# Attention products rewritten: plain-fp32 block-diagonal scores and values in place of the split q/k operands

A Trainium2 kernel in raw Bass, reviewed for correctness before it was run.

## The reference

~~~python
import numpy as np
import jax
import jax.numpy as jnp
def _softmax(x, axis=-1):
    return jax.nn.softmax(x, axis=axis)
def _gelu(x):
    return jax.nn.gelu(x, approximate=True)
def _silu(x):
    return jax.nn.silu(x)
def _sigmoid(x):
    return jax.nn.sigmoid(x)
def _layernorm(x, axis=-1, eps=1e-05):
    m = jnp.mean(x, axis=axis, keepdims=True)
    v = jnp.var(x, axis=axis, keepdims=True)
    return (x - m) / jnp.sqrt(v + eps)
def _scatter_add(tgt, idx, src, axis=0):
    return tgt.at[idx].add(src)
def _segment_sum(src, seg, n):
    return jax.ops.segment_sum(src, seg, n)
kernel_name = 'mk_adj_resnorm_d2_adj_r2_57f39b'
def setup_inputs(seed: int=0):
    np.random.seed(seed)
    _w = jnp.asarray
    def _rec_inputs():
        import jax
        import jax.numpy as jnp
        _gk = jax.random.key(seed)
        x = -0.000125 + 0.9999 * jax.random.normal(jax.random.fold_in(_gk, 1), (128, 64, 512), jnp.float32)
        _a = jax.random.bernoulli(jax.random.fold_in(_gk, 2), 0.125, (64, 64))
        adj = _a.astype(jnp.int32)
        return (x, adj)
    x, adj = _rec_inputs()
    def _L0_gnn_setup():
        import jax, jax.numpy as jnp
        import numpy as np
        B, N, E, H = (64, 256, 512, 16)
        DH = E // H
        key = jax.random.key(seed)
        ks = jax.random.split(key, 5)
        x = jax.random.normal(ks[0], (B, N, E), dtype=jnp.float32)
        Wqkv = jax.random.normal(ks[1], (E, 3 * E), dtype=jnp.float32) * 0.02
        bqkv = jnp.zeros((3 * E,), dtype=jnp.float32)
        Wproj = jax.random.normal(ks[2], (E, E), dtype=jnp.float32) * 0.02
        bproj = jnp.zeros((E,), dtype=jnp.float32)
        adj = jax.random.randint(ks[3], (N, N), 0, 2, dtype=jnp.int32)
        return {'x': x, 'Wqkv': Wqkv, 'bqkv': bqkv, 'Wproj': Wproj, 'bproj': bproj, 'adj': adj}
    _L0_gnn_all = _L0_gnn_setup()
    _L0_gnn_in = {k: v for k, v in _L0_gnn_all.items() if k in ('Wqkv', 'bqkv', 'Wproj', 'bproj')}
    del _L0_gnn_all
    def _L1_gnn_setup():
        import jax, jax.numpy as jnp
        import numpy as np
        B, N, E, H = (64, 256, 512, 16)
        DH = E // H
        key = jax.random.key(seed)
        ks = jax.random.split(key, 5)
        x = jax.random.normal(ks[0], (B, N, E), dtype=jnp.float32)
        Wqkv = jax.random.normal(ks[1], (E, 3 * E), dtype=jnp.float32) * 0.02
        bqkv = jnp.zeros((3 * E,), dtype=jnp.float32)
        Wproj = jax.random.normal(ks[2], (E, E), dtype=jnp.float32) * 0.02
        bproj = jnp.zeros((E,), dtype=jnp.float32)
        adj = jax.random.randint(ks[3], (N, N), 0, 2, dtype=jnp.int32)
        return {'x': x, 'Wqkv': Wqkv, 'bqkv': bqkv, 'Wproj': Wproj, 'bproj': bproj, 'adj': adj}
    _L1_gnn_all = _L1_gnn_setup()
    _L1_gnn_in = {k: v for k, v in _L1_gnn_all.items() if k in ('Wqkv', 'bqkv', 'Wproj', 'bproj')}
    del _L1_gnn_all
    return {'x': x, 'adj': adj, 'L0_gnn_Wqkv': _L0_gnn_in['Wqkv'], 'L0_gnn_bqkv': _L0_gnn_in['bqkv'], 'L0_gnn_Wproj': _L0_gnn_in['Wproj'], 'L0_gnn_bproj': _L0_gnn_in['bproj'], 'L1_gnn_Wqkv': _L1_gnn_in['Wqkv'], 'L1_gnn_bqkv': _L1_gnn_in['bqkv'], 'L1_gnn_Wproj': _L1_gnn_in['Wproj'], 'L1_gnn_bproj': _L1_gnn_in['bproj']}
def reference(x, adj, L0_gnn_Wqkv, L0_gnn_bqkv, L0_gnn_Wproj, L0_gnn_bproj, L1_gnn_Wqkv, L1_gnn_bqkv, L1_gnn_Wproj, L1_gnn_bproj):
    import jax
    import jax.numpy as jnp
    def _L0_gnn_ref(x, Wqkv, bqkv, Wproj, bproj, adj):
        import jax, jax.numpy as jnp
        import numpy as np
        B, N, E, H = (64, 256, 512, 16)
        DH = E // H
        b, n, e = x.shape
        h, dh = (H, e // H)
        qkv = (x @ Wqkv + bqkv).reshape(b, n, 3, h, dh)
        qkv = jnp.transpose(qkv, (2, 0, 3, 1, 4))
        q, k, v = (qkv[0], qkv[1], qkv[2])
        mask = adj + jnp.eye(n, dtype=adj.dtype) > 0
        scale = 1.0 / jnp.sqrt(jnp.asarray(dh, dtype=x.dtype))
        scores = jnp.einsum('bhnd,bhmd->bhnm', q, k) * scale
        scores = jnp.where(mask[None, None], scores, jnp.finfo(scores.dtype).min)
        attn = jax.nn.softmax(scores, axis=-1)
        y = jnp.einsum('bhnm,bhmd->bhnd', attn, v)
        y = jnp.transpose(y, (0, 2, 1, 3)).reshape(b, n, e)
        return y @ Wproj + bproj
    def _L1_gnn_ref(x, Wqkv, bqkv, Wproj, bproj, adj):
        import jax, jax.numpy as jnp
        import numpy as np
        B, N, E, H = (64, 256, 512, 16)
        DH = E // H
        b, n, e = x.shape
        h, dh = (H, e // H)
        qkv = (x @ Wqkv + bqkv).reshape(b, n, 3, h, dh)
        qkv = jnp.transpose(qkv, (2, 0, 3, 1, 4))
        q, k, v = (qkv[0], qkv[1], qkv[2])
        mask = adj + jnp.eye(n, dtype=adj.dtype) > 0
        scale = 1.0 / jnp.sqrt(jnp.asarray(dh, dtype=x.dtype))
        scores = jnp.einsum('bhnd,bhmd->bhnm', q, k) * scale
        scores = jnp.where(mask[None, None], scores, jnp.finfo(scores.dtype).min)
        attn = jax.nn.softmax(scores, axis=-1)
        y = jnp.einsum('bhnm,bhmd->bhnd', attn, v)
        y = jnp.transpose(y, (0, 2, 1, 3)).reshape(b, n, e)
        return y @ Wproj + bproj
    x = _layernorm(x + _L0_gnn_ref(x, L0_gnn_Wqkv, L0_gnn_bqkv, L0_gnn_Wproj, L0_gnn_bproj, adj), axis=-1)
    x = _layernorm(x + _L1_gnn_ref(x, L1_gnn_Wqkv, L1_gnn_bqkv, L1_gnn_Wproj, L1_gnn_bproj, adj), axis=-1)
    return x
_drawn_inputs = setup_inputs
def setup_inputs(seed=0):
    import zlib
    import numpy as np
    out = dict(_drawn_inputs(seed))
    spreads = {'L0_gnn_bqkv': (0.0, 0.1),
     'L0_gnn_bproj': (0.0, 0.1),
     'L1_gnn_bqkv': (0.0, 0.1),
     'L1_gnn_bproj': (0.0, 0.1)}
    factors = {}
    for name, (base, spread) in spreads.items():
        noise = np.random.default_rng([zlib.crc32(name.encode()), seed]).standard_normal(out[name].shape)
        drawn = base * np.exp(spread * noise) if base else spread * noise
        out[name] = jnp.asarray(drawn.astype(out[name].dtype))
    for name, factor in factors.items():
        out[name] = (out[name] * factor).astype(out[name].dtype)
    return out
~~~

## The kernel before

This version passed the check below.

~~~python
from contextlib import ExitStack
import concourse.bass as bass
import concourse.mybir as mybir
F32 = mybir.dt.float32
F32R = mybir.dt.float32r
I32 = mybir.dt.int32
ALU = mybir.AluOpType
ACT = mybir.ActivationFunctionType
AX_X = mybir.AxisListType.X
P = 128
NODES = 64
E = 512
HEADS = 16
DH = E // HEADS
TOKENS = 128 * NODES
GROUP = 512
STAGES = TOKENS // GROUP
PAIRS = GROUP // P
KT = E // P
BLK = 4
WCOLS = 4 * E
V0, PROJ0 = 2 * E, 3 * E
PARTS = WCOLS // E
LAYER_PAIRS = STAGES * PAIRS
ALL_PAIRS = 2 * LAYER_PAIRS
BEFORE, FIRST, REFRESH_QK, REFRESH_V, REFRESH_PROJ, LAST = -1, 0, STAGES - 2, STAGES - 1, STAGES, 2 * STAGES - 1
REFRESHED = {(REFRESH_QK, 2): 0, (REFRESH_QK, 3): 1, (REFRESH_V, 0): 2}
LOADED = {(REFRESH_QK, 3): 1, (REFRESH_V, 0): 2, (REFRESH_V, 1): 3}
EPS = 1e-5
MASKED = -3.0e38
SCALE = float(DH) ** -0.5
UNITS = 12
LANES = 3
def build(nc, x, adj, weights, out):
    ctx = ExitStack()
    with ctx:
        def sb(name, shape, dt=F32):
            return ctx.enter_context(nc.sbuf_tensor(name, shape, dt))
        def sem(name):
            return ctx.enter_context(nc.semaphore(name))
        hidden = nc.dram_tensor("hidden", [TOKENS, E], F32).ap()
        w_hi = sb("w_hi", [P, KT, WCOLS], F32R)
        w_lo = sb("w_lo", [P, KT, WCOLS], F32R)
        w_raw = sb("w_raw", [P, KT, E])
        bias_qkv = sb("bias_qkv", [P, 2, 12])
        bias_v_wide = sb("bias_v_wide", [P, KT, P])
        bias_out = sb("bias_out", [P, E])
        x_in = sb("x_in", [P, PAIRS, E])
        x_res = sb("x_res", [P, 2, PAIRS, E])
        xT_hi = sb("xT_hi", [P, KT, GROUP], F32R)
        xT_lo = sb("xT_lo", [P, KT, GROUP], F32R)
        qkT = sb("qkT", [P, 2, 8, GROUP])
        w_raw_kv = qkT[:, 1].rearrange("p (i kt) t -> p i kt t", i=2)
        q_hi = sb("q_hi", [P, BLK, 2, P], F32R)
        q_lo = sb("q_lo", [P, BLK, 2, P], F32R)
        k_hi = sb("k_hi", [P, BLK, 2, 4, NODES], F32R)
        k_lo = sb("k_lo", [P, BLK, 2, 4, NODES], F32R)
        v_sel = sb("v_sel", [P, 2, PAIRS, 2, E // 2])
        probs = sb("probs", [P, 2, HEADS * NODES])
        probsT = sb("probsT", [P, 2 * GROUP])
        yT_hi = sb("yT_hi", [P, 2, 2 * P], F32R)
        yT_lo = sb("yT_lo", [P, 2, 2 * P], F32R)
        row_max = sb("row_max", [P, HEADS])
        row_sum = sb("row_sum", [P, HEADS])
        row_inv = sb("row_inv", [P, HEADS])
        stats = sb("stats", [P, 6])
        mean_var = sb("mean_var", [P, 2, 2])
        var_eps = sb("var_eps", [P, 1])
        rstd = sb("rstd", [P, 2])
        minus_half = sb("minus_half", [P, 1])
        epsilon = sb("epsilon", [P, 1])
        ident = sb("ident", [P, P])
        eye = sb("eye", [P, NODES])
        adj_in = sb("adj_in", [P, NODES], I32)
        mask = sb("mask", [P, NODES])
        acc = ctx.enter_context(nc.psum_tensor("acc", [P, 4, 512], F32))
        att = ctx.enter_context(nc.psum_tensor("att", [P, 4, 512], F32))
        adj_loaded = sem("adj_loaded")
        x_loaded = sem("x_loaded")
        w_loaded = [sem(f"w_loaded{part}") for part in range(PARTS)]
        bias_loaded = sem("bias_loaded")
        bproj_loaded = sem("bproj_loaded")
        stored = [sem(f"stored{b}") for b in range(PAIRS)]
        store_begun = sem("store_begun")
        bias_mixed = sem("bias_mixed")
        xT_ready = sem("xT_ready")
        unit_ready = [sem(f"unit_ready{i}") for i in range(LANES)]
        scores_ready = sem("scores_ready")
        probsT_ready = sem("probsT_ready")
        yT_ready = sem("yT_ready")
        proj_ready = sem("proj_ready")
        attend_begun = sem("attend_begun")
        w_hi_done = sem("w_hi_done")
        xT_hi_done = sem("xT_hi_done")
        unit_saved = [sem(f"unit_saved{i}") for i in range(LANES)]
        exp_done = sem("exp_done")
        probsT_saved = sem("probsT_saved")
        yT_hi_done = sem("yT_hi_done")
        operands_hi_done = sem("operands_hi_done")
        setup = sem("setup")
        wide_done = sem("wide_done")
        w_lo_done = sem("w_lo_done")
        bias_out_done = sem("bias_out_done")
        xT_lo_done = sem("xT_lo_done")
        masked_done = sem("masked_done")
        max_done = sem("max_done")
        shifted_done = sem("shifted_done")
        sum_done = sem("sum_done")
        inv_done = sem("inv_done")
        probs_done = sem("probs_done")
        yT_lo_done = sem("yT_lo_done")
        operands_lo_done = sem("operands_lo_done")
        residual_done = sem("residual_done")
        stats_done = sem("stats_done")
        mean_var_done = sem("mean_var_done")
        aggregate_begun = sem("aggregate_begun")
        normed_done = sem("normed_done")
        zeroed = sem("zeroed")
        operands_zeroed = sem("operands_zeroed")
        consts_done = sem("consts_done")
        x_res_done = sem("x_res_done")
        var_eps_done = sem("var_eps_done")
        rstd_done = sem("rstd_done")
        block = ctx.enter_context(nc.Block())
        def unit_place(u):
            return u % LANES, u // LANES
        def operand_places(q, k, par, p):
            tok = slice(P * p, P * (p + 1))
            yield (q[:].rearrange("p c b (g t) -> p c (b g) t", g=2)[:, :, 0:4:3, :],
                   qkT[:, par, 0:BLK, tok].rearrange("p c (b t) -> p c b t", b=2))
            for a in range(4):
                rows = slice(DH * a, DH * (a + 1))
                yield k[rows, :, :, a, :], qkT[rows, par, BLK:2 * BLK, tok].rearrange("p c (b t) -> p c b t", b=2)
        def stages(eng, stage):
            def alone(k):
                stage(PAIRS * k, k % 2, int(k >= STAGES), k)
            def loop(k, end, layer):
                with eng.Fori(PAIRS * k, PAIRS * (end - 2) + 1, 2 * PAIRS) as n:
                    stage(n, 1, layer, None)
                    stage(n + PAIRS, 0, layer, None)
            alone(0)
            loop(1, STAGES - 3, 0)
            for k in range(STAGES - 3, STAGES + 1):
                alone(k)
            loop(STAGES + 1, 2 * STAGES - 3, 1)
            for k in range(2 * STAGES - 3, 2 * STAGES):
                alone(k)
        def part_columns(part):
            return slice(E * part, E * (part + 1))
        def raw_weights(layer, part):
            return w_raw_kv[:, part - 1] if layer == 0 and part in (1, 2) else w_raw[:]
        @block.sync
        def _(sp):
            def rows_of(tensor, first_pair, pairs):
                return tensor.rearrange("(t p) e -> p t e", p=P)[:, bass.ds(first_pair, pairs), :]
            def load_weights(layer, part):
                wqkv, _, wproj, _ = weights[layer]
                src = wproj if part == 3 else wqkv[:, part_columns(part)]
                sp.dma_start(raw_weights(layer, part), src.rearrange("(kt p) c -> p kt c", p=P)).then_inc(w_loaded[part], 16)
            def load_bproj(layer):
                sp.dma_start(bias_out[:], weights[layer][3].partition_broadcast(P)).then_inc(bproj_loaded, 16)
            def store(pair, layer, q, par):
                sp.dma_start(rows_of(out if layer else hidden, pair - layer * LAYER_PAIRS, 1),
                             x_res[:, par, q:q + 1, :]).then_inc(stored[q], 16)
            for b in (2, 3):
                sp.sem_inc(stored[b], 16)
            sp.dma_start(x_in[:], rows_of(x, 0, PAIRS)).then_inc(x_loaded, 16)
            load_weights(0, 0)
            for layer in range(2):
                sp.dma_start(bias_qkv[:, layer, :], weights[layer][1]).then_inc(bias_loaded, 16)
            load_weights(0, 1)
            for half in range(2):
                sp.dma_start(adj_in[NODES * half:NODES * (half + 1), :], adj).then_inc(adj_loaded, 16)
            load_weights(0, 2)
            load_bproj(0)
            sp.wait_ge(w_lo_done, 1)
            load_weights(0, 3)
            sp.wait_ge(xT_ready, PAIRS)
            sp.wait_ge(x_res_done, PAIRS)
            sp.dma_start(x_in[:], rows_of(x, PAIRS, PAIRS)).then_inc(x_loaded, 16)
            sp.wait_ge(w_lo_done, PARTS)
            sp.wait_ge(bias_mixed, 1)
            load_weights(1, 0)
            def stage(n, par, layer, k):
                for p in range(PAIRS):
                    if (k, p) in LOADED:
                        part = LOADED[k, p]
                        sp.wait_ge(w_lo_done, PARTS + part)
                        load_weights(1, part)
                    q = (p + 2) % 4
                    if not (k == FIRST and p < 2):
                        sp.wait_ge(normed_done, n + p - 1).then_inc(store_begun, 1)
                        if k != FIRST:
                            sp.wait_ge(stored[q], 4 * n)
                        store(n + p - 2, 0 if k == REFRESH_PROJ and p < 2 else layer, q, par if p > 1 else 1 - par)
                    if p == 2 and k not in (LAST - 1, LAST):
                        sp.wait_ge(xT_ready, n + 2 * PAIRS)
                        sp.wait_ge(x_res_done, n + 2 * PAIRS)
                        if k in (REFRESH_QK, REFRESH_V):
                            for b in range(PAIRS):
                                sp.wait_ge(stored[b], 16 * 2 + 16 * (b // 2))
                            sp.dma_start(x_in[:], rows_of(hidden, n + 2 * PAIRS - LAYER_PAIRS, PAIRS)).then_inc(x_loaded, 16)
                        elif layer:
                            if k == REFRESH_PROJ:
                                for b in range(PAIRS):
                                    sp.wait_ge(stored[b], 16 * STAGES + 16 * (b // 2))
                            sp.dma_start(x_in[:], rows_of(hidden, n + 2 * PAIRS - LAYER_PAIRS, PAIRS)).then_inc(x_loaded, 16)
                        else:
                            sp.dma_start(x_in[:], rows_of(x, n + 2 * PAIRS, PAIRS)).then_inc(x_loaded, 16)
                    if (k, p) == (REFRESH_QK, 3):
                        sp.wait_ge(x_res_done, LAYER_PAIRS)
                        load_bproj(1)
            stages(sp, stage)
            for pair in (ALL_PAIRS - 2, ALL_PAIRS - 1):
                sp.wait_ge(normed_done, pair + 1)
                sp.wait_ge(stored[pair % 4], 4 * ALL_PAIRS)
                store(pair, 1, pair % 4, 1)
            for b in range(PAIRS):
                sp.wait_ge(stored[b], 2 * 16 * STAGES + 16 * (b // 2))
        @block.tensor
        def _(pe):
            def transpose_x(n, k):
                pe.wait_ge(x_loaded, 4 * n + 16)
                for ft in range(KT):
                    if k == BEFORE:
                        pass
                    elif ft < LANES:
                        pe.wait_ge(unit_saved[ft], n)
                    elif k == FIRST:
                        pe.wait_ge(bias_out_done, 1)
                    else:
                        pe.wait_ge(residual_done, n - PAIRS - 1)
                    for t in range(PAIRS):
                        last = nc.tensor.transpose(acc[:, ft, P * t:P * (t + 1)],
                                                   x_in[:, t, P * ft:P * (ft + 1)], ident[:])
                    last.then_inc(xT_ready, 1)
            def unit(u, n, fresh=None):
                lane, turn = unit_place(u)
                if fresh is not None and u % 4 == 0:
                    pe.wait_ge(w_lo_done, PARTS * fresh + u // 4 + 1)
                if turn == 0:
                    pe.wait_ge(xT_lo_done, n + PAIRS)
                else:
                    pe.wait_ge(unit_saved[lane], n + turn)
                for kt in range(KT):
                    for i, (w, xt) in enumerate(((w_hi, xT_hi), (w_hi, xT_lo), (w_lo, xT_hi))):
                        if u < 8:
                            fixed, moving = w[:, kt, P * u:P * (u + 1)], xt[:, kt, :]
                        else:
                            fixed, moving = xt[:, kt, P * (u - 8):P * (u - 7)], w[:, kt, V0:PROJ0]
                        last = nc.tensor.matmul(acc[:, lane, :], fixed, moving,
                                                start=(kt == 0 and i == 0), stop=(kt == KT - 1 and i == 2))
                last.then_inc(unit_ready[lane], 1)
            def scores(n, p):
                pe.wait_ge(operands_lo_done, n + p + 1)
                for blk in range(BLK):
                    cols = slice(256 * (blk % 2), 256 * (blk % 2 + 1))
                    for b in range(2):
                        for i, (q, k) in enumerate(((q_hi, k_hi), (q_hi, k_lo), (q_lo, k_hi))):
                            last = nc.tensor.matmul(att[:, blk // 2, cols], q[:, blk, b, :],
                                                    k[:, blk, b, :, :].rearrange("p a m -> p (a m)"),
                                                    start=(b == 0 and i == 0), stop=(b == 1 and i == 2))
                last.then_inc(scores_ready, 1)
            def transpose_probs(n, p):
                pe.wait_ge(probs_done, n + p)
                for t in range(8):
                    last = nc.tensor.transpose(att[:, 2 + t // 4, P * (t % 4):P * (t % 4 + 1)],
                                               probs[:, (p + 1) % 2, P * t:P * (t + 1)], ident[:])
                last.then_inc(probsT_ready, 1)
            def attend(n, p, par, drained):
                q = (p + 3) % 4
                vpar = par if p else 1 - par
                if drained:
                    pe.wait_ge(masked_done, n + p + 1)
                if p == 1:
                    for i in range(LANES):
                        pe.wait_ge(unit_saved[i], n + PAIRS)
                pe.wait_ge(probsT_saved, n + p).then_inc(attend_begun, 1)
                for a in range(4):
                    for j in range(2):
                        for s in range(2):
                            rows = slice(NODES * s, NODES * (s + 1))
                            for b in range(2):
                                last = nc.tensor.matmul(
                                    att[DH * a:DH * (a + 1), s, P * j + NODES * b:P * j + NODES * (b + 1)],
                                    v_sel[rows, vpar, q, b, P * j + DH * a:P * j + DH * (a + 1)],
                                    probsT[rows, P * (2 * a + j) + NODES * b:P * (2 * a + j) + NODES * (b + 1)],
                                    start=True, stop=True)
                last.then_inc(yT_ready, 1)
            def project(n, p, k):
                if (k, p) == (FIRST, 1):
                    pe.wait_ge(w_lo_done, PARTS)
                if (k, p) == (REFRESH_PROJ, 1):
                    pe.wait_ge(w_lo_done, 2 * PARTS)
                pe.wait_ge(yT_lo_done, n + p)
                if not (k == FIRST and p == 1):
                    pe.wait_ge(residual_done, n + p - 1)
                for blk in range(BLK):
                    for i, (w, yt) in enumerate(((w_hi, yT_hi), (w_lo, yT_hi), (w_hi, yT_lo))):
                        last = nc.tensor.matmul(acc[:, 3, :], yt[:, blk % 2, P * (blk // 2):P * (blk // 2 + 1)],
                                                w[:, blk, PROJ0:WCOLS],
                                                start=(blk == 0 and i == 0), stop=(blk == BLK - 1 and i == 2))
                last.then_inc(proj_ready, 1)
            def mix_bias(layer, bank):
                pe.wait_ge(wide_done, layer + 1)
                pe.wait_ge(w_loaded[3], 16 * (layer + 1))
                for kt in range(KT):
                    last = nc.tensor.matmul(bank, bias_v_wide[:, kt, :], w_raw[:, kt, :],
                                            start=(kt == 0), stop=(kt == KT - 1))
                last.then_inc(bias_mixed, 1)
            pe.wait_ge(consts_done, 5)
            transpose_x(0, BEFORE)
            for u in range(UNITS):
                unit(u, 0, fresh=0)
                if u == 7:
                    mix_bias(0, acc[:, 3, :])
            def stage(n, par, layer, k):
                fresh = 1 if k == REFRESH_V else None
                if k != LAST:
                    transpose_x(n + PAIRS, k)
                for p in range(PAIRS):
                    before = not (k == FIRST and p == 0)
                    scores(n, p)
                    if k != LAST:
                        unit(3 * p, n + PAIRS, fresh)
                    if before:
                        if (k, p) == (REFRESH_V, 2):
                            pe.wait_ge(bias_out_done, 2)
                        transpose_probs(n, p)
                    if k != LAST:
                        unit(3 * p + 1, n + PAIRS, fresh)
                    if before:
                        attend(n, p, par, True)
                    if (k, p) == (REFRESH_V, 1):
                        mix_bias(1, att[:, 2, :])
                    if k != LAST:
                        unit(3 * p + 2, n + PAIRS, fresh)
                    if before:
                        project(n, p, k)
            stages(pe, stage)
            transpose_probs(ALL_PAIRS, 0)
            attend(ALL_PAIRS, 0, 0, False)
            project(ALL_PAIRS, 0, None)
        @block.scalar
        def _(act):
            def split_x(n):
                for ft in range(KT):
                    act.wait_ge(xT_ready, n + ft + 1)
                    nc.scalar.activation(xT_hi[:, ft, :], acc[:, ft, :], ACT.Copy).then_inc(xT_hi_done, 1)
            def save(u, n, par, layer):
                lane, turn = unit_place(u)
                act.wait_ge(unit_ready[lane], n + turn + 1)
                if u < 8:
                    nc.scalar.activation(qkT[:, par, u, :], acc[:, lane, :], ACT.Identity,
                                         bias=bias_qkv[:, layer, u:u + 1]).then_inc(unit_saved[lane], 1)
                    return
                for b in range(2):
                    for s in range(2):
                        src = acc[NODES * b:NODES * (b + 1), lane, :].rearrange("t (j s c) -> t s j c", j=2, s=2)
                        dst = v_sel[NODES * s:NODES * (s + 1), par, u - 8, b, :].rearrange("t (j c) -> t j c", j=2)
                        last = nc.scalar.activation(dst, src[:, s, :, :], ACT.Copy)
                last.then_inc(unit_saved[lane], 1)
            def operands_hi(n, p, par, free):
                if p == 0:
                    act.wait_ge(unit_saved[0], n + 3)
                    act.wait_ge(unit_saved[1], n + 3)
                    act.wait_ge(unit_saved[2], n + 2)
                if free:
                    act.wait_ge(scores_ready, n + p)
                for dst, src in operand_places(q_hi, k_hi, par, p):
                    last = nc.scalar.activation(dst, src, ACT.Copy)
                last.then_inc(operands_hi_done, 1)
            def save_probsT(n, p):
                act.wait_ge(probsT_ready, n + p)
                nc.scalar.activation(probsT[:].rearrange("t (b c) -> t b c", b=2), att[:, 2:4, :],
                                     ACT.Copy).then_inc(probsT_saved, 1)
            def split_y(n, p):
                act.wait_ge(yT_ready, n + p)
                nc.scalar.activation(yT_hi[:], att[:, 0:2, 0:2 * P], ACT.Copy).then_inc(yT_hi_done, 1)
            def split_weights(layer, part):
                act.wait_ge(w_loaded[part], 16 * (layer + 1))
                nc.scalar.activation(w_hi[:, :, part_columns(part)], raw_weights(layer, part), ACT.Copy).then_inc(w_hi_done, 1)
            split_x(0)
            split_weights(0, 0)
            split_weights(0, 1)
            act.wait_ge(bias_loaded, 32)
            for u in range(UNITS):
                save(u, 0, 0, 0)
                if u == 0:
                    split_weights(0, 2)
                if u == 2:
                    split_weights(0, 3)
                if u == 7:
                    act.wait_ge(operands_zeroed, 4)
                    operands_hi(0, 0, 0, False)
            def stage(n, par, layer, k):
                product_layer = 1 if k == REFRESH_V else layer
                if k != LAST:
                    split_x(n + PAIRS)
                for p in range(PAIRS):
                    before = not (k == FIRST and p == 0)
                    if (k, p) == (REFRESH_PROJ, 1):
                        act.wait_ge(proj_ready, LAYER_PAIRS)
                        split_weights(1, 3)
                    if p < 3:
                        operands_hi(n, p + 1, par, True)
                    elif k != LAST:
                        operands_hi(n + PAIRS, 0, 1 - par, True)
                    if k != LAST:
                        save(3 * p, n + PAIRS, 1 - par, product_layer)
                    if before:
                        save_probsT(n, p)
                    act.wait_ge(shifted_done, n + p + 1)
                    nc.scalar.activation(probs[:, p % 2, :], probs[:, p % 2, :], ACT.Exp,
                                         scale=SCALE).then_inc(exp_done, 1)
                    if k != LAST:
                        save(3 * p + 1, n + PAIRS, 1 - par, product_layer)
                    if before:
                        split_y(n, p)
                    if (k, p) in REFRESHED:
                        split_weights(1, REFRESHED[k, p])
                    if k != LAST:
                        save(3 * p + 2, n + PAIRS, 1 - par, product_layer)
            stages(act, stage)
            save_probsT(ALL_PAIRS, 0)
            split_y(ALL_PAIRS, 0)
        @block.vector
        def _(dve):
            def by_head(ap):
                return ap.unsqueeze(2).broadcast_to([P, HEADS, NODES])
            def split_x(n):
                for ft in range(KT):
                    dve.wait_ge(xT_hi_done, n + ft + 1)
                    nc.vector.tensor_tensor(xT_lo[:, ft, :], acc[:, ft, :], xT_hi[:, ft, :].bitcast(F32),
                                            ALU.subtract).then_inc(xT_lo_done, 1)
            def shift_scores(n, p):
                heads = probs[:, p % 2, :].rearrange("t (h m) -> t h m", h=HEADS)
                dve.wait_ge(scores_ready, n + p + 1)
                nc.vector.tensor_tensor(
                    probs[:, p % 2, :].rearrange("t (a b m) -> t b a m", a=4, b=BLK),
                    att[:, 0:2, :].rearrange("t g (b a m) -> t (g b) a m", a=4, b=2),
                    mask[:].unsqueeze(1).unsqueeze(1).broadcast_to([P, BLK, 4, NODES]),
                    ALU.add).then_inc(masked_done, 1)
                dve.wait_ge(masked_done, n + p + 1)
                nc.vector.tensor_reduce(row_max[:], heads, AX_X, ALU.max).then_inc(max_done, 1)
                dve.wait_ge(max_done, n + p + 1)
                nc.vector.tensor_tensor(heads, heads, by_head(row_max[:]), ALU.subtract).then_inc(shifted_done, 1)
            def operands_lo(n, p, par):
                dve.wait_ge(operands_hi_done, n + p + 1)
                for (dst, src), (hi, _) in zip(operand_places(q_lo, k_lo, par, p), operand_places(q_hi, k_hi, par, p)):
                    last = nc.vector.tensor_tensor(dst, src, hi.bitcast(F32), ALU.subtract)
                last.then_inc(operands_lo_done, 1)
            def sum_probs(n, p):
                heads = probs[:, p % 2, :].rearrange("t (h m) -> t h m", h=HEADS)
                dve.wait_ge(exp_done, n + p + 1)
                nc.vector.tensor_reduce(row_sum[:], heads, AX_X, ALU.add).then_inc(sum_done, 1)
                dve.wait_ge(sum_done, n + p + 1)
                nc.vector.reciprocal(row_inv[:], row_sum[:]).then_inc(inv_done, 1)
            def normalise_probs(n, p):
                heads = probs[:, p % 2, :].rearrange("t (h m) -> t h m", h=HEADS)
                dve.wait_ge(inv_done, n + p + 1)
                nc.vector.tensor_tensor(heads, heads, by_head(row_inv[:]), ALU.mult).then_inc(probs_done, 1)
            def split_y(n, p):
                dve.wait_ge(yT_hi_done, n + p)
                nc.vector.tensor_tensor(yT_lo[:], att[:, 0:2, 0:2 * P], yT_hi[:].bitcast(F32),
                                        ALU.subtract).then_inc(yT_lo_done, 1)
            def residual(n, p, par):
                q = (p + 3) % 4
                rpar = par if p else 1 - par
                dve.wait_ge(proj_ready, n + p)
                dve.wait_ge(x_res_done, n + p)
                nc.vector.tensor_tensor(x_res[:, rpar, q, :], acc[:, 3, :], x_res[:, rpar, q, :],
                                        ALU.add).then_inc(residual_done, 1)
                dve.wait_ge(residual_done, n + p)
                nc.vector.bn_stats(stats[:], x_res[:, rpar, q, :]).then_inc(stats_done, 1)
                dve.wait_ge(stats_done, n + p).then_inc(aggregate_begun, 1)
                nc.vector.bn_aggr(mean_var[:, q % 2, :], stats[:]).then_inc(mean_var_done, 1)
            def normalise(n, p, par):
                q = (p + 2) % 4
                rpar = par if p > 1 else 1 - par
                dve.wait_ge(rstd_done, n + p - 1)
                nc.vector.tensor_scalar(x_res[:, rpar, q, :], x_res[:, rpar, q, :], mean_var[:, q % 2, 0:1],
                                        rstd[:, q % 2:q % 2 + 1], ALU.subtract, ALU.mult).then_inc(normed_done, 1)
            def split_weights(layer, part):
                dve.wait_ge(w_hi_done, PARTS * layer + part + 1)
                cols = part_columns(part)
                nc.vector.tensor_tensor(w_lo[:, :, cols], raw_weights(layer, part), w_hi[:, :, cols].bitcast(F32),
                                        ALU.subtract).then_inc(w_lo_done, 1)
            def widen_bias(layer):
                nc.vector.tensor_copy(bias_v_wide[:], bias_qkv[:, layer, 8:12].unsqueeze(2)
                                      .broadcast_to([P, KT, P])).then_inc(wide_done, 1)
            def finish_bias(layer, bank):
                dve.wait_ge(bproj_loaded, 16 * (layer + 1))
                dve.wait_ge(bias_mixed, layer + 1)
                nc.vector.tensor_tensor(bias_out[:], bank, bias_out[:], ALU.add).then_inc(bias_out_done, 1)
            split_x(0)
            split_weights(0, 0)
            split_weights(0, 1)
            dve.wait_ge(adj_loaded, 32)
            dve.wait_ge(consts_done, 5)
            nc.vector.tensor_tensor(mask[:], adj_in[:], eye[:], ALU.add).then_inc(setup, 1)
            dve.wait_ge(setup, 1)
            nc.vector.tensor_scalar(mask[:], mask[:], 0.0, 1.0, ALU.is_gt, ALU.subtract).then_inc(setup, 1)
            dve.wait_ge(setup, 2)
            nc.vector.tensor_scalar(mask[:], mask[:], -MASKED, None, ALU.mult).then_inc(setup, 1)
            dve.wait_ge(setup, 3)
            dve.wait_ge(bias_loaded, 32)
            widen_bias(0)
            split_weights(0, 2)
            split_weights(0, 3)
            dve.wait_ge(operands_zeroed, 4)
            operands_lo(0, 0, 0)
            finish_bias(0, acc[:, 3, :])
            widen_bias(1)
            def stage(n, par, layer, k):
                if k != LAST:
                    split_x(n + PAIRS)
                for p in range(PAIRS):
                    shift_scores(n, p)
                    if (k, p) == (REFRESH_PROJ, 1):
                        split_weights(1, 3)
                    if not (k == FIRST and p < 2):
                        normalise(n, p, par)
                    if p < 3:
                        operands_lo(n, p + 1, par)
                    elif k != LAST:
                        operands_lo(n + PAIRS, 0, 1 - par)
                    sum_probs(n, p)
                    if not (k == FIRST and p == 0):
                        split_y(n, p)
                    normalise_probs(n, p)
                    if (k, p) in REFRESHED:
                        split_weights(1, REFRESHED[k, p])
                    if (k, p) == (REFRESH_V, 1):
                        finish_bias(1, att[:, 2, :])
                    if not (k == FIRST and p == 0):
                        residual(n, p, par)
            stages(dve, stage)
            normalise(ALL_PAIRS, 0, 0)
            split_y(ALL_PAIRS, 0)
            residual(ALL_PAIRS, 0, 0)
            normalise(ALL_PAIRS, 1, 0)
        @block.gpsimd
        def _(pool):
            nc.gpsimd.memset(ident[:], 0.0).then_inc(zeroed, 1)
            nc.gpsimd.memset(eye[:], 0.0).then_inc(zeroed, 1)
            for t in (q_hi, q_lo, k_hi, k_lo):
                nc.gpsimd.memset(t[:].bitcast(F32), 0.0).then_inc(operands_zeroed, 1)
            nc.gpsimd.memset(minus_half[:], -0.5).then_inc(consts_done, 1)
            nc.gpsimd.memset(epsilon[:], EPS).then_inc(consts_done, 1)
            pool.wait_ge(zeroed, 2)
            nc.gpsimd.affine_select(out=ident[:], in_=ident[:], compare_op=ALU.not_equal, fill=1.0, base=0,
                                    pattern=[[-1, P]], channel_multiplier=1).then_inc(consts_done, 1)
            nc.gpsimd.affine_select(out=eye[:], in_=eye[:], compare_op=ALU.not_equal, fill=1.0, base=0,
                                    pattern=[[-1, NODES]], channel_multiplier=1).then_inc(consts_done, 1)
            pool.wait_ge(consts_done, 4)
            nc.gpsimd.affine_select(out=eye[:], in_=eye[:], compare_op=ALU.not_equal, fill=1.0, base=-NODES,
                                    pattern=[[-1, NODES]], channel_multiplier=1).then_inc(consts_done, 1)
            def add_bias(n, par, k):
                pool.wait_ge(x_loaded, 4 * n + 16)
                for t in range(PAIRS):
                    if k != FIRST:
                        pool.wait_ge(stored[t], 4 * n - 16 + 16 * (t // 2))
                    nc.gpsimd.tensor_tensor(x_res[:, par, t, :], x_in[:, t, :], bias_out[:], ALU.add).then_inc(x_res_done, 1)
            def inverse_deviation(n, p):
                q = (p + 3) % 2
                pool.wait_ge(mean_var_done, n + p)
                nc.gpsimd.tensor_tensor(var_eps[:], mean_var[:, q, 1:2], epsilon[:], ALU.add).then_inc(var_eps_done, 1)
                pool.wait_ge(var_eps_done, n + p)
                nc.gpsimd.tensor_tensor(rstd[:, q:q + 1], var_eps[:], minus_half[:], ALU.pow).then_inc(rstd_done, 1)
            pool.wait_ge(bias_out_done, 1)
            add_bias(0, 0, FIRST)
            def stage(n, par, layer, k):
                for p in range(PAIRS):
                    if p == 2 and k != LAST:
                        if k == REFRESH_V:
                            pool.wait_ge(bias_out_done, 2)
                        add_bias(n + PAIRS, 1 - par, k)
                    if not (k == FIRST and p == 0):
                        inverse_deviation(n, p)
            stages(pool, stage)
            inverse_deviation(ALL_PAIRS, 0)
_WEIGHTS = ["Wqkv", "bqkv", "Wproj", "bproj"]
def kernel(**inputs):
    import numpy as _np
    import concourse.bacc as _bacc
    from concourse import mybir as _mybir
    from concourse.bass_utils import run_bass_kernel_spmd as _run
    nc = _bacc.Bacc("TRN2", target_bir_lowering=False, num_devices=1)
    arrays = {}
    def given(name, shape=None):
        a = _np.asarray(inputs[name])
        a = a.reshape(shape) if shape else a
        if name.endswith("bqkv"):
            a = a.reshape(-1, P).T
        a = _np.ascontiguousarray(a)
        arrays[f"in_{name}"] = a
        return nc.dram_tensor(f"in_{name}", a.shape, _mybir.dt.from_np(a.dtype), kind="ExternalInput").ap()
    x = given("x", (TOKENS, E))
    adj = given("adj")
    weights = [[given(f"L{layer}_gnn_{w}") for w in _WEIGHTS] for layer in range(2)]
    out = nc.dram_tensor("out", (TOKENS, E), F32, kind="ExternalOutput").ap()
    build(nc, x, adj, weights, out)
    r = _run(nc, [arrays], core_ids=[0])
    return _np.asarray(r.results[0]["out"]).reshape(inputs["x"].shape)
~~~

## The change

The change drops the hi/lo split of q and k. Scores become one fp32 matmul per head block and graph, with `qkT` read in place as the stationary operand and a zero-padded block-diagonal `k_diag` as the moving one. The value product uses a block-diagonal `v_diag`, so each matmul contracts all 128 partitions and fills 64 output rows, and y lands in one PSUM bank in natural feature order. This removes the Vector engine's `operands_lo` pass and cuts the number of matmuls.

~~~diff
--- before.py
+++ after.py
@@ -50,17 +50,14 @@
         xT_hi = sb("xT_hi", [P, KT, GROUP], F32R)
         xT_lo = sb("xT_lo", [P, KT, GROUP], F32R)
         qkT = sb("qkT", [P, 2, 8, GROUP])
         w_raw_kv = qkT[:, 1].rearrange("p (i kt) t -> p i kt t", i=2)
-        q_hi = sb("q_hi", [P, BLK, 2, P], F32R)
-        q_lo = sb("q_lo", [P, BLK, 2, P], F32R)
-        k_hi = sb("k_hi", [P, BLK, 2, 4, NODES], F32R)
-        k_lo = sb("k_lo", [P, BLK, 2, 4, NODES], F32R)
-        v_sel = sb("v_sel", [P, 2, PAIRS, 2, E // 2])
+        k_diag = sb("k_diag", [P, BLK, 2, 4, NODES])
+        v_diag = sb("v_diag", [P, 2, PAIRS, 2, HEADS // 2, 2 * DH])
         probs = sb("probs", [P, 2, HEADS * NODES])
         probsT = sb("probsT", [P, 2 * GROUP])
-        yT_hi = sb("yT_hi", [P, 2, 2 * P], F32R)
-        yT_lo = sb("yT_lo", [P, 2, 2 * P], F32R)
+        yT_hi = sb("yT_hi", [P, KT, P], F32R)
+        yT_lo = sb("yT_lo", [P, KT, P], F32R)
         row_max = sb("row_max", [P, HEADS])
         row_sum = sb("row_sum", [P, HEADS])
         row_inv = sb("row_inv", [P, HEADS])
         stats = sb("stats", [P, 6])
@@ -95,9 +92,9 @@
         unit_saved = [sem(f"unit_saved{i}") for i in range(LANES)]
         exp_done = sem("exp_done")
         probsT_saved = sem("probsT_saved")
         yT_hi_done = sem("yT_hi_done")
-        operands_hi_done = sem("operands_hi_done")
+        k_placed = sem("k_placed")
         setup = sem("setup")
         wide_done = sem("wide_done")
         w_lo_done = sem("w_lo_done")
         bias_out_done = sem("bias_out_done")
@@ -108,30 +105,23 @@
         sum_done = sem("sum_done")
         inv_done = sem("inv_done")
         probs_done = sem("probs_done")
         yT_lo_done = sem("yT_lo_done")
-        operands_lo_done = sem("operands_lo_done")
         residual_done = sem("residual_done")
         stats_done = sem("stats_done")
         mean_var_done = sem("mean_var_done")
         aggregate_begun = sem("aggregate_begun")
         normed_done = sem("normed_done")
         zeroed = sem("zeroed")
-        operands_zeroed = sem("operands_zeroed")
+        k_zeroed = sem("k_zeroed")
+        v_zeroed = sem("v_zeroed")
         consts_done = sem("consts_done")
         x_res_done = sem("x_res_done")
         var_eps_done = sem("var_eps_done")
         rstd_done = sem("rstd_done")
         block = ctx.enter_context(nc.Block())
         def unit_place(u):
             return u % LANES, u // LANES
-        def operand_places(q, k, par, p):
-            tok = slice(P * p, P * (p + 1))
-            yield (q[:].rearrange("p c b (g t) -> p c (b g) t", g=2)[:, :, 0:4:3, :],
-                   qkT[:, par, 0:BLK, tok].rearrange("p c (b t) -> p c b t", b=2))
-            for a in range(4):
-                rows = slice(DH * a, DH * (a + 1))
-                yield k[rows, :, :, a, :], qkT[rows, par, BLK:2 * BLK, tok].rearrange("p c (b t) -> p c b t", b=2)
         def stages(eng, stage):
             def alone(k):
                 stage(PAIRS * k, k % 2, int(k >= STAGES), k)
             def loop(k, end, layer):
@@ -250,17 +240,16 @@
                             fixed, moving = xt[:, kt, P * (u - 8):P * (u - 7)], w[:, kt, V0:PROJ0]
                         last = nc.tensor.matmul(acc[:, lane, :], fixed, moving,
                                                 start=(kt == 0 and i == 0), stop=(kt == KT - 1 and i == 2))
                 last.then_inc(unit_ready[lane], 1)
-            def scores(n, p):
-                pe.wait_ge(operands_lo_done, n + p + 1)
+            def scores(n, p, par):
+                pe.wait_ge(k_placed, n + p + 1)
                 for blk in range(BLK):
-                    cols = slice(256 * (blk % 2), 256 * (blk % 2 + 1))
                     for b in range(2):
-                        for i, (q, k) in enumerate(((q_hi, k_hi), (q_hi, k_lo), (q_lo, k_hi))):
-                            last = nc.tensor.matmul(att[:, blk // 2, cols], q[:, blk, b, :],
-                                                    k[:, blk, b, :, :].rearrange("p a m -> p (a m)"),
-                                                    start=(b == 0 and i == 0), stop=(b == 1 and i == 2))
+                        last = nc.tensor.matmul(att[NODES * b:NODES * (b + 1), blk // 2, 256 * (blk % 2):256 * (blk % 2 + 1)],
+                                                qkT[:, par, blk, P * p + NODES * b:P * p + NODES * (b + 1)],
+                                                k_diag[:, blk, b, :, :].rearrange("p a m -> p (a m)"),
+                                                start=True, stop=True)
                 last.then_inc(scores_ready, 1)
             def transpose_probs(n, p):
                 pe.wait_ge(probs_done, n + p)
                 for t in range(8):
@@ -275,18 +264,17 @@
                 if p == 1:
                     for i in range(LANES):
                         pe.wait_ge(unit_saved[i], n + PAIRS)
                 pe.wait_ge(probsT_saved, n + p).then_inc(attend_begun, 1)
-                for a in range(4):
-                    for j in range(2):
-                        for s in range(2):
-                            rows = slice(NODES * s, NODES * (s + 1))
-                            for b in range(2):
-                                last = nc.tensor.matmul(
-                                    att[DH * a:DH * (a + 1), s, P * j + NODES * b:P * j + NODES * (b + 1)],
-                                    v_sel[rows, vpar, q, b, P * j + DH * a:P * j + DH * (a + 1)],
-                                    probsT[rows, P * (2 * a + j) + NODES * b:P * (2 * a + j) + NODES * (b + 1)],
-                                    start=True, stop=True)
+                for t in range(KT):
+                    for b in range(2):
+                        for half in range(2):
+                            heads = 2 * t + half
+                            last = nc.tensor.matmul(
+                                att[NODES * half:NODES * (half + 1), 0, P * t + NODES * b:P * t + NODES * (b + 1)],
+                                v_diag[:, vpar, q, b, heads, :],
+                                probsT[:, P * heads + NODES * b:P * heads + NODES * (b + 1)],
+                                start=True, stop=True)
                 last.then_inc(yT_ready, 1)
             def project(n, p, k):
                 if (k, p) == (FIRST, 1):
                     pe.wait_ge(w_lo_done, PARTS)
@@ -296,9 +284,9 @@
                 if not (k == FIRST and p == 1):
                     pe.wait_ge(residual_done, n + p - 1)
                 for blk in range(BLK):
                     for i, (w, yt) in enumerate(((w_hi, yT_hi), (w_lo, yT_hi), (w_hi, yT_lo))):
-                        last = nc.tensor.matmul(acc[:, 3, :], yt[:, blk % 2, P * (blk // 2):P * (blk // 2 + 1)],
+                        last = nc.tensor.matmul(acc[:, 3, :], yt[:, blk, :],
                                                 w[:, blk, PROJ0:WCOLS],
                                                 start=(blk == 0 and i == 0), stop=(blk == BLK - 1 and i == 2))
                 last.then_inc(proj_ready, 1)
             def mix_bias(layer, bank):
@@ -319,9 +307,9 @@
                 if k != LAST:
                     transpose_x(n + PAIRS, k)
                 for p in range(PAIRS):
                     before = not (k == FIRST and p == 0)
-                    scores(n, p)
+                    scores(n, p, par)
                     if k != LAST:
                         unit(3 * p, n + PAIRS, fresh)
                     if before:
                         if (k, p) == (REFRESH_V, 2):
@@ -354,30 +342,32 @@
                     nc.scalar.activation(qkT[:, par, u, :], acc[:, lane, :], ACT.Identity,
                                          bias=bias_qkv[:, layer, u:u + 1]).then_inc(unit_saved[lane], 1)
                     return
                 for b in range(2):
-                    for s in range(2):
-                        src = acc[NODES * b:NODES * (b + 1), lane, :].rearrange("t (j s c) -> t s j c", j=2, s=2)
-                        dst = v_sel[NODES * s:NODES * (s + 1), par, u - 8, b, :].rearrange("t (j c) -> t j c", j=2)
-                        last = nc.scalar.activation(dst, src[:, s, :, :], ACT.Copy)
+                    for half in range(2):
+                        src = acc[NODES * b:NODES * (b + 1), lane, :].rearrange("t (h s c) -> t s h c", s=2, c=DH)
+                        dst = v_diag[NODES * half:NODES * (half + 1), par, u - 8, b, :, DH * half:DH * (half + 1)]
+                        last = nc.scalar.activation(dst, src[:, half, :, :], ACT.Copy)
                 last.then_inc(unit_saved[lane], 1)
-            def operands_hi(n, p, par, free):
+            def place_k(n, p, par, free):
                 if p == 0:
                     act.wait_ge(unit_saved[0], n + 3)
                     act.wait_ge(unit_saved[1], n + 3)
                     act.wait_ge(unit_saved[2], n + 2)
                 if free:
                     act.wait_ge(scores_ready, n + p)
-                for dst, src in operand_places(q_hi, k_hi, par, p):
-                    last = nc.scalar.activation(dst, src, ACT.Copy)
-                last.then_inc(operands_hi_done, 1)
+                for a in range(4):
+                    rows = slice(DH * a, DH * (a + 1))
+                    src = qkT[rows, par, BLK:2 * BLK, P * p:P * (p + 1)].rearrange("p c (b t) -> p c b t", b=2)
+                    last = nc.scalar.activation(k_diag[rows, :, :, a, :], src, ACT.Copy)
+                last.then_inc(k_placed, 1)
             def save_probsT(n, p):
                 act.wait_ge(probsT_ready, n + p)
                 nc.scalar.activation(probsT[:].rearrange("t (b c) -> t b c", b=2), att[:, 2:4, :],
                                      ACT.Copy).then_inc(probsT_saved, 1)
             def split_y(n, p):
                 act.wait_ge(yT_ready, n + p)
-                nc.scalar.activation(yT_hi[:], att[:, 0:2, 0:2 * P], ACT.Copy).then_inc(yT_hi_done, 1)
+                nc.scalar.activation(yT_hi[:].rearrange("p c t -> p (c t)"), att[:, 0, :], ACT.Copy).then_inc(yT_hi_done, 1)
             def split_weights(layer, part):
                 act.wait_ge(w_loaded[part], 16 * (layer + 1))
                 nc.scalar.activation(w_hi[:, :, part_columns(part)], raw_weights(layer, part), ACT.Copy).then_inc(w_hi_done, 1)
             split_x(0)
@@ -390,10 +380,11 @@
                     split_weights(0, 2)
                 if u == 2:
                     split_weights(0, 3)
                 if u == 7:
-                    act.wait_ge(operands_zeroed, 4)
-                    operands_hi(0, 0, 0, False)
+                    act.wait_ge(k_zeroed, 1)
+                    place_k(0, 0, 0, False)
+                    act.wait_ge(v_zeroed, 1)
             def stage(n, par, layer, k):
                 product_layer = 1 if k == REFRESH_V else layer
                 if k != LAST:
                     split_x(n + PAIRS)
@@ -402,11 +393,11 @@
                     if (k, p) == (REFRESH_PROJ, 1):
                         act.wait_ge(proj_ready, LAYER_PAIRS)
                         split_weights(1, 3)
                     if p < 3:
-                        operands_hi(n, p + 1, par, True)
+                        place_k(n, p + 1, par, True)
                     elif k != LAST:
-                        operands_hi(n + PAIRS, 0, 1 - par, True)
+                        place_k(n + PAIRS, 0, 1 - par, True)
                     if k != LAST:
                         save(3 * p, n + PAIRS, 1 - par, product_layer)
                     if before:
                         save_probsT(n, p)
@@ -436,21 +427,14 @@
             def shift_scores(n, p):
                 heads = probs[:, p % 2, :].rearrange("t (h m) -> t h m", h=HEADS)
                 dve.wait_ge(scores_ready, n + p + 1)
                 nc.vector.tensor_tensor(
-                    probs[:, p % 2, :].rearrange("t (a b m) -> t b a m", a=4, b=BLK),
-                    att[:, 0:2, :].rearrange("t g (b a m) -> t (g b) a m", a=4, b=2),
-                    mask[:].unsqueeze(1).unsqueeze(1).broadcast_to([P, BLK, 4, NODES]),
-                    ALU.add).then_inc(masked_done, 1)
+                    heads, att[:, 0:2, :].rearrange("t g (h m) -> t (g h) m", m=NODES),
+                    mask[:].unsqueeze(1).broadcast_to([P, HEADS, NODES]), ALU.add).then_inc(masked_done, 1)
                 dve.wait_ge(masked_done, n + p + 1)
                 nc.vector.tensor_reduce(row_max[:], heads, AX_X, ALU.max).then_inc(max_done, 1)
                 dve.wait_ge(max_done, n + p + 1)
                 nc.vector.tensor_tensor(heads, heads, by_head(row_max[:]), ALU.subtract).then_inc(shifted_done, 1)
-            def operands_lo(n, p, par):
-                dve.wait_ge(operands_hi_done, n + p + 1)
-                for (dst, src), (hi, _) in zip(operand_places(q_lo, k_lo, par, p), operand_places(q_hi, k_hi, par, p)):
-                    last = nc.vector.tensor_tensor(dst, src, hi.bitcast(F32), ALU.subtract)
-                last.then_inc(operands_lo_done, 1)
             def sum_probs(n, p):
                 heads = probs[:, p % 2, :].rearrange("t (h m) -> t h m", h=HEADS)
                 dve.wait_ge(exp_done, n + p + 1)
                 nc.vector.tensor_reduce(row_sum[:], heads, AX_X, ALU.add).then_inc(sum_done, 1)
@@ -461,9 +445,10 @@
                 dve.wait_ge(inv_done, n + p + 1)
                 nc.vector.tensor_tensor(heads, heads, by_head(row_inv[:]), ALU.mult).then_inc(probs_done, 1)
             def split_y(n, p):
                 dve.wait_ge(yT_hi_done, n + p)
-                nc.vector.tensor_tensor(yT_lo[:], att[:, 0:2, 0:2 * P], yT_hi[:].bitcast(F32),
+                nc.vector.tensor_tensor(yT_lo[:].rearrange("p c t -> p (c t)"), att[:, 0, :],
+                                        yT_hi[:].bitcast(F32).rearrange("p c t -> p (c t)"),
                                         ALU.subtract).then_inc(yT_lo_done, 1)
             def residual(n, p, par):
                 q = (p + 3) % 4
                 rpar = par if p else 1 - par
@@ -507,10 +492,8 @@
             dve.wait_ge(bias_loaded, 32)
             widen_bias(0)
             split_weights(0, 2)
             split_weights(0, 3)
-            dve.wait_ge(operands_zeroed, 4)
-            operands_lo(0, 0, 0)
             finish_bias(0, acc[:, 3, :])
             widen_bias(1)
             def stage(n, par, layer, k):
                 if k != LAST:
@@ -520,12 +503,8 @@
                     if (k, p) == (REFRESH_PROJ, 1):
                         split_weights(1, 3)
                     if not (k == FIRST and p < 2):
                         normalise(n, p, par)
-                    if p < 3:
-                        operands_lo(n, p + 1, par)
-                    elif k != LAST:
-                        operands_lo(n + PAIRS, 0, 1 - par)
                     sum_probs(n, p)
                     if not (k == FIRST and p == 0):
                         split_y(n, p)
                     normalise_probs(n, p)
@@ -543,10 +522,9 @@
         @block.gpsimd
         def _(pool):
             nc.gpsimd.memset(ident[:], 0.0).then_inc(zeroed, 1)
             nc.gpsimd.memset(eye[:], 0.0).then_inc(zeroed, 1)
-            for t in (q_hi, q_lo, k_hi, k_lo):
-                nc.gpsimd.memset(t[:].bitcast(F32), 0.0).then_inc(operands_zeroed, 1)
+            nc.gpsimd.memset(k_diag[:], 0.0).then_inc(k_zeroed, 1)
             nc.gpsimd.memset(minus_half[:], -0.5).then_inc(consts_done, 1)
             nc.gpsimd.memset(epsilon[:], EPS).then_inc(consts_done, 1)
             pool.wait_ge(zeroed, 2)
             nc.gpsimd.affine_select(out=ident[:], in_=ident[:], compare_op=ALU.not_equal, fill=1.0, base=0,
@@ -555,8 +533,9 @@
                                     pattern=[[-1, NODES]], channel_multiplier=1).then_inc(consts_done, 1)
             pool.wait_ge(consts_done, 4)
             nc.gpsimd.affine_select(out=eye[:], in_=eye[:], compare_op=ALU.not_equal, fill=1.0, base=-NODES,
                                     pattern=[[-1, NODES]], channel_multiplier=1).then_inc(consts_done, 1)
+            nc.gpsimd.memset(v_diag[:], 0.0).then_inc(v_zeroed, 1)
             def add_bias(n, par, k):
                 pool.wait_ge(x_loaded, 4 * n + 16)
                 for t in range(PAIRS):
                     if k != FIRST:
~~~

## The check

The check is the build for the chip, then a run in the instruction-level simulator with its race detector on. The run must end, and the outputs must be finite and agree with the reference within bounds. The ways it can end:

A. it passes
B. a data race: two accesses to the same memory (SBUF, PSUM or DRAM) that nothing orders, a PSUM bank conflict among them
C. a semaphore race: a wait that different increments can meet, or an increment or clear that is not ordered with a wait and can change what the wait sees
D. deadlock or hang: instructions wait on each other for ever, whether the build finds the cycle, the simulator stops, or the run times out
E. NaN or inf turns up in an output or on the way
F. wrong values: finite, but they differ from the reference by more than the check allows
G. a read of memory that was never written or still holds another tile's data, or an access out of bounds
H. the build refuses the kernel: no space, an operand or instruction that the hardware rules do not allow, or a check of the builder such as low-precision accumulation
I. the chip stops the program with an error

## The review, before the run

**Layouts.** Score column `512*(blk//2) + 256*(blk%2) + 64*a + m` equals `64*head + m`, so the new mask add over 16 heads is in natural order. `probsT` chunk h holds heads 2h and 2h+1 on its two partition halves. `v_diag[:, vpar, q, b, heads, :]` is block diagonal over the same halves. The output row `64*half + 32*s + c` in block t is feature `128*t + 64*half + 32*s + c`, which matches `w[:, blk, PROJ0:WCOLS]`. Safe.

**Space.** 40 KiB per partition is removed (q 8, k 16, v_sel 16) and 40 KiB is added (k_diag 8, v_diag 32). The total stays near 206 KiB, as before.

**Zero blocks.** ACT waits `k_zeroed` before the first `place_k` and `v_zeroed` before unit 8 is saved. PE inherits both through `k_placed` and `probsT_saved`. No unwritten read.

**k_diag.** `place_k(n, p)` waits `scores_ready >= n+p`, which is the end of `scores(n, p-1)`. `scores(n, p)` waits `k_placed >= n+p+1`. The counts match over all trips, with no cycle.

**qkT, now read by PE.** The saves of q units precede `place_k(n, 0)`, which waits lanes 0 and 1 at n+3 and lane 2 at n+2; this covers units 0 to 7. Overwriting that parity in stage n+4 follows `place_k(n+4, 1)`, which waits `scores_ready >= n+5`. Safe.

**v_diag reuse.** `save(8, ...)` follows `split_y(n, 2)`, hence `attend(n, 2)`, hence the last reader `attend(n, 0)`. Safe.

**yT and att banks 2 and 3.** `project` waits `yT_lo_done`, and `attend` waits `probsT_saved`. Safe.

**Several `start=True` groups in one bank.** Each is a single matmul on its own columns or its own output partitions, and nothing accumulates across them. The old `attend` did the same. Safe.

**att banks 0 and 1.** This place deserves the least trust. PE writes scores there, DVE reads them in `shift_scores`, PE rewrites bank 0 in `attend`, and ACT and DVE read y. In a normal trip, `attend(n, p)` does `pe.wait_ge(masked_done, n + p + 1)` and `project` waits `yT_lo_done`. The next `scores` is therefore ordered behind every reader.

At `k == FIRST, p == 0`, `before` is false, so `attend` and `project` are both skipped. PE then executes `scores(0,0)`, `unit(0,4)`, `unit(1,4)`, `unit(2,4)`, `scores(0,1)`:

- The three units have turn 0, so they wait only `xT_lo_done >= 8`. DVE raises that in `split_x(4)`, before `shift_scores(0,0)`.
- `scores(0,1)` waits `k_placed >= 2`. ACT raises that in `place_k(0,1)`, whose only relevant wait is `scores_ready >= 1`: the scores exist, not that DVE has read them.
- `transpose_x(4, FIRST)` waits `x_loaded`, `unit_saved >= 4` and `bias_out_done >= 1`, all from before the read.

No chain leads from the DVE read of `att[:, 0:2, :]` (the add that raises `masked_done` to 1) to the PE write by `scores(0,1)`. The old code had one: `pe.wait_ge(operands_lo_done, n + p + 1)`. `operands_lo(0,1)` came after `shift_scores(0,0)` in the Vector stream, and that function itself waits `masked_done`. Removing the pass removed the edge.

The PSUM page of the Trainium skill says that a TensorE write and a VectorE access to the same bank and quadrant at once is a collision, so this is a bank hazard as well as a data hazard. Thirty-six 512-column matmuls sit between the two `scores` calls, so the read probably finishes first and the values may come out right. A detector that follows ordering will still report the pair.

**Build.** The fp32 matmul with 64 output rows starting at partition 64 is milder than the old 32-row tiles. The `v_diag` memset has more dimensions than earlier ones but is contiguous.

**Numerics.** Plain fp32 products replace a three-term split; no loss expected.

Chances: A 9%, B 82%, C 1%, D 1%, E 1%, F 2%, G 1%, H 3%, I 0%.

Forecast: B

## The result

The version failed with a data race.

~~~text
PsumBankConflict: PSUM bank conflict (core 0): PE WRITE(att) and the earlier DVE READ(att) both use PSUM bank 4, partitions 0-31, and nothing orders them: the earlier instruction is DVE instruction #19 and engine PE is only synchronized with DVE instructions through #18. Two engines may not access one 2048-byte PSUM bank within the same 32-partition quadrant at the same time, reads included and whether or not their bytes overlap (here partitions 0-127 on DVE and 0-63 on PE): the bank is one single-ported RAM per partition and the hardware does not arbitrate. On trn2 the NEFF runs to completion and NRT reports TRAINIUM_NC_ERROR_TYPE_PSUM_COLLISION (NRT_EXEC_COMPLETED_WITH_ERR, code 1004), a colliding read can return corrupted data and a colliding Activation or DVE write is mostly dropped; measured for every pairing of a PE write, an Activation read or write and a DVE read or write in one block, clean across quadrants and across banks. Order the two with a semaphore wait, or put them on different banks. (neuron-cc's scheduler fences such pairs, in a pass concourse does not run; Tile serializes the accesses to each PSUM bank.)
Prior Instruction I-6303 : DVE TensorTensor wait:S[scores_ready]>=1 out=[dt.float32@probs_set:[[2048, 128], [1, 1024]]] in=[dt.float32@att_set:[[2048, 128], [1, 1024]], dt.float32@mask_set:[[64, 128], [0, 16], [1, 64]]] op=AluOpType.add  update:S[masked_done]++1
Current Instruction I-682 :  PE Matmult wait:S[k_placed]>=2 out=[dt.float32@att_set:[[2048, 64], [1, 256]]] in=[dt.float32@k_diag_set:[[2048, 128], [1, 256]], dt.float32@qkT_set+128:[[8192, 128], [1, 64]]] start_tensor_calc=True stop_tensor_calc=True tile_size=(128, 64) tile_position=(0, 0) 
~~~

## The repair

A later version passed the same check. Against the failing version:

~~~diff
--- before.py
+++ after.py
@@ -241,7 +241,9 @@
                         last = nc.tensor.matmul(acc[:, lane, :], fixed, moving,
                                                 start=(kt == 0 and i == 0), stop=(kt == KT - 1 and i == 2))
                 last.then_inc(unit_ready[lane], 1)
-            def scores(n, p, par):
+            def scores(n, p, par, k):
+                if (k, p) == (FIRST, 1):
+                    pe.wait_ge(masked_done, 1)
                 pe.wait_ge(k_placed, n + p + 1)
                 for blk in range(BLK):
                     for b in range(2):
@@ -308,7 +310,7 @@
                     transpose_x(n + PAIRS, k)
                 for p in range(PAIRS):
                     before = not (k == FIRST and p == 0)
-                    scores(n, p, par)
+                    scores(n, p, par, k)
                     if k != LAST:
                         unit(3 * p, n + PAIRS, fresh)
                     if before:
~~~

## Why

**The fault.** `scores` writes banks 0 and 1 of `att`, and `shift_scores` on the Vector engine reads them through `att[:, 0:2, :]`. The next `scores` may write only after that read. In a normal trip `attend` supplies the order with `pe.wait_ge(masked_done, n + p + 1)`, but `attend` is guarded by `before`. For `k == FIRST, p == 0`, `before` is false, so both `attend` and `project` are skipped.

In that one trip the earlier version ordered the pair by other means. `scores` waited `operands_lo_done`, and `operands_lo(n, p + 1, par)` stood after `shift_scores(n, p)` in the Vector stream. The change deleted that pass and replaced the wait with `pe.wait_ge(k_placed, n + p + 1)`. `k_placed` is raised by the Scalar engine in `place_k`, which waits `scores_ready`. That shows the scores exist, not that they have been read.

**The message, counted out.** Vector compute instructions in code order:

- four in `split_x(0)`: #1–4
- `split_weights` parts 0 and 1: #5–6
- three mask operations: #7–9
- `widen_bias(0)`: #10
- `split_weights` parts 2 and 3: #11–12
- `finish_bias`: #13
- `widen_bias(1)`: #14
- `split_x(4)` in the first stage: #15–18
- the mask add of `shift_scores(0, 0)`: #19

On the Tensor engine, `unit(0, 4)`, `unit(1, 4)` and `unit(2, 4)` have turn 0 and wait `xT_lo_done` at 8, which #18 raises. This is the tool's "only synchronized with DVE instructions through #18".

The current instruction waits `S[k_placed]>=2`, which is n = 0, p = 1. Its operand `qkT_set+128` and its 64 output partitions at position 0 make it the first matmul of `scores(0, 1)`, with blk 0 and b 0. It writes one of the two banks that #19 reads.

**The repair.** The line that cures it is `pe.wait_ge(masked_done, 1)` under `if (k, p) == (FIRST, 1):`. #19 is the first instruction to raise `masked_done`, and it does so on completion, so the write now follows the read. This is a real order, not a silenced check. It cannot form a cycle: by then the Tensor engine has already waited for #18, and #19's own wait is `scores_ready` at 1, from `scores(0, 0)`, which comes earlier in the Tensor stream.

One trip is enough. From `scores(0, 2)` on, an `attend` with its `masked_done` wait lies between each pair of `scores` calls. The `yT_lo_done` wait in `project` then covers the y readers. The repaired version passed with only this wait added.

The extra parameter `k` in `scores` and its call only carry the condition. The repair leaves `k_diag`, `v_diag`, the memsets and the new `yT` layout untouched, so they are not at fault.

**Not settled.** The run stopped at this pair, so it does not show what values the failing version would have produced. Nor does it show whether read and write would overlap in time on hardware.

## On a chip

It could do harm. The PSUM page of the Trainium skill says a TensorE write that meets a VectorE read in one bank and quadrant raises a collision error and can corrupt the read, and nothing in the code orders this pair. Thirty-six matmuls in the code lie between the two `scores` calls, so an actual overlap may be rare; no run shown settles that.

## The review in hindsight

The review was right, in both the letter and the place. The deciding step was to take the one trip where `before` is false and list what the Tensor engine waits on between `scores(0,0)` and `scores(0,1)`: `xT_lo_done >= 8`, raised "before `shift_scores(0,0)`", and `k_placed >= 2`, raised by an engine whose only relevant wait was `scores_ready >= 1`.

It then asked what the deleted wait had ordered besides its own operands. It found that `operands_lo(0,1)` came after `shift_scores(0,0)` in the Vector stream. The tool's #18 and #19 are the two ends of the gap it described.

Its claim that normal trips are ordered by the `masked_done` wait in `attend` is borne out by the repair, which adds a wait only for the first stage at p = 1. No flaw in its reasoning shows in the results.

## What to carry to other kernels

When a pass on one engine is removed, list everything its semaphore ordered, including earlier instructions of that engine that the wait covered because the pass came after them. A wait moved to another engine's semaphore can lose those edges. Check the first trip separately wherever a guard skips the block that normally holds the protecting wait. In PSUM, count the reader as well as the writer, by bank and 32-partition quadrant.
